# A change to a kernel

A Trainium2 kernel in Tile for eight cores. Each change is traced through the code before it is run; then its result is given, and at the end why.

## The inputs

From the reference program:

~~~python
kernel_name = 'mk_xattn_ffn_d1_seqx_r4_675066'
~~~

The reference program's inputs, by name, type and shape, before any split over the cores:

~~~text
x: bfloat16 [8, 256, 512]
ctx_2048: bfloat16 [8, 256, 512]
L0_xattn_Wq: bfloat16 [512, 512]
L0_xattn_bq: bfloat16 [512]
L0_xattn_Wkv: bfloat16 [512, 1024]
L0_xattn_bkv: bfloat16 [1024]
L0_xattn_Wp: bfloat16 [512, 512]
L0_xattn_bp: bfloat16 [512]
L0_ffn_w_gating: bfloat16 [2, 512, 2048]
L0_ffn_w_linear: bfloat16 [2048, 512]
~~~

## The kernel

This version passes the check below.

~~~python
import math
import concourse.bass as bass
import concourse.masks as masks
from concourse import mybir
DT = mybir.dt
AF = mybir.ActivationFunctionType
ALU = mybir.AluOpType
AX = mybir.AxisListType
BF, F32, F16, I16, U16, U8 = DT.bfloat16, DT.float32, DT.float16, DT.int16, DT.uint16, DT.uint8
LN255 = math.log(255.0)
RND16 = float(2.0**30)
def input_shard_spec():
    c8 = ("core_a", "core_b", "hbm")
    return {
        "x": (c8, None, None),
        "ctx_2048": (c8, None, None),
        "L0_ffn_w_gating": (None, None, c8),
        "L0_ffn_w_linear": (c8, None),
    }
def kernel(tc, ins, outs):
    nc = tc.nc
    out = outs[0]
    x, ctx = ins["x"], ins["ctx_2048"]
    Wq, bq = ins["L0_xattn_Wq"], ins["L0_xattn_bq"]
    Wkv, bkv = ins["L0_xattn_Wkv"], ins["L0_xattn_bkv"]
    Wp, bp = ins["L0_xattn_Wp"], ins["L0_xattn_bp"]
    Wg, Wl = ins["L0_ffn_w_gating"], ins["L0_ffn_w_linear"]
    scale = 1.0 / math.sqrt(32.0)
    with (
        tc.sbuf_pool(name="const", bufs=1) as cp,
        tc.sbuf_pool(name="work", bufs=2) as wp,
        tc.sbuf_pool(name="pp", bufs=3) as p3,
        tc.psum_pool(name="ps", bufs=1) as pp,
    ):
        def ps_s(shape, dtype=F32):
            return pp.tile(shape, dtype, name="ps_s", tag="s", bufs=3)
        def ps_t(shape, dtype=F32):
            return pp.tile(shape, dtype, name="ps_t", tag="t", bufs=1)
        def ps_o(shape, dtype=F32):
            return pp.tile(shape, dtype, name="ps_o", tag="o", bufs=1)
        ctx_sb = cp.tile([128, 2, 512], BF, name="ctx_sb")
        x_sb = cp.tile([128, 2, 512], BF, name="x_sb")
        wk_sb = cp.tile([128, 4, 512], BF, name="wk_sb")
        wv_sb = cp.tile([128, 4, 512], BF, name="wv_sb")
        wq_sb = cp.tile([128, 4, 512], BF, name="wq_sb")
        wp_sb = cp.tile([128, 4, 512], BF, name="wp_sb")
        bkv_sb = cp.tile([1, 1024], BF, name="bkv_sb")
        bq_sb = cp.tile([1, 512], BF, name="bq_sb")
        bp_sb = cp.tile([1, 512], BF, name="bp_sb")
        wgr = cp.tile([128, 2, 4, 256], BF, name="wgr")
        wlr = cp.tile([128, 2, 512], BF, name="wlr")
        nc.sync.dma_start(out=ctx_sb[:], in_=ctx[0].rearrange("(t p) c -> p t c", p=128))
        nc.scalar.dma_start(out=wk_sb[:], in_=Wkv[:, 0:512].rearrange("(a p) c -> p a c", p=128))
        nc.sync.dma_start(out=bkv_sb[:], in_=bkv[None, :])
        nc.sync.dma_start(out=x_sb[:], in_=x[0].rearrange("(t p) c -> p t c", p=128))
        nc.scalar.dma_start(out=wv_sb[:], in_=Wkv[:, 512:1024].rearrange("(a p) c -> p a c", p=128))
        nc.sync.dma_start(out=bq_sb[:], in_=bq[None, :])
        nc.sync.dma_start(out=wq_sb[:], in_=Wq[:, :].rearrange("(a p) c -> p a c", p=128))
        nc.sync.dma_start(out=wp_sb[:], in_=Wp[:, :].rearrange("(a p) c -> p a c", p=128))
        nc.sync.dma_start(out=bp_sb[:], in_=bp[None, :])
        nc.sync.dma_start(out=wgr[:, 0], in_=Wg[0].rearrange("(a p) f -> p a f", p=128))
        nc.sync.dma_start(out=wgr[:, 1], in_=Wg[1].rearrange("(a p) f -> p a f", p=128))
        nc.sync.dma_start(out=wlr[:], in_=Wl[:, :].rearrange("(b p) c -> p b c", p=128))
        idb = cp.tile([128, 128], BF, name="idb")
        masks.make_identity(nc, idb[:])
        idf = cp.tile([128, 128], F32, name="idf")
        masks.make_identity(nc, idf[:])
        ones = cp.tile([1, 256], BF, name="ones")
        nc.vector.memset(ones[:], 1.0)
        mhalf = cp.tile([128, 1], F32, name="mhalf")
        nc.vector.memset(mhalf[:], -0.5)
        qz = cp.tile([128, 4, 4, 256], BF, name="qz")
        nc.vector.memset(qz[:].rearrange("p a b c -> p (a b c)").bitcast(DT.uint32), 0)
        kt = [cp.tile([128, 8, 256], BF, name=f"kt{g}") for g in range(4)]
        vall = cp.tile([128, 8, 2, 512], BF, name="vall")
        vmx_all = cp.tile([128, 8, 4], F32, name="vmx_all")
        wg_all = cp.tile([128, 8, 2048], BF, name="wg_all")
        wl_all = cp.tile([128, 8, 1024], BF, name="wl_all")
        y_all = [cp.tile([128, 8, 512], BF, name=f"y_all{i}") for i in range(2)]
        with tc.collective(
            replica_groups=[list(range(8))],
            shared_outs=[t[:] for t in (*kt, vall, vmx_all, wg_all, wl_all, *y_all)],
            sems=10,
        ) as cc:
            def bcast(dst, src, k):
                inc = cc.remote_dma_broadcast_einops(dst, src, remote_sem=cc.sems[k], repeat="R p f -> S p R f")
                cc.wait_inc(cc.sems[k], inc, acquire=[dst])
            def transpose_tok(src_sb, name):
                dst = cp.tile([128, 4, 256], BF, name=name)
                pt = ps_s([128, 4, 256], BF)
                for t in range(2):
                    for a in range(4):
                        nc.tensor.transpose(pt[:, a, t * 128:(t + 1) * 128], src_sb[:, t, a * 128:(a + 1) * 128], idb[:])
                nc.scalar.copy(dst[:, 0:2], pt[:, 0:2])
                nc.vector.tensor_copy(dst[:, 2:4], pt[:, 2:4])
                return dst
            def proj_tok(aT, w_sb, b_ap, t):
                pt = ps_s([128, 512])
                for a in range(4):
                    nc.tensor.matmul(pt[:], lhsT=aT[:, a, t * 128:(t + 1) * 128], rhs=w_sb[:, a, :], start=(a == 0), stop=False)
                nc.tensor.matmul(pt[:], lhsT=ones[:, 0:128], rhs=b_ap, start=False, stop=True)
                return pt
            def quant_heads(pt, deq, pre, sign):
                mx = wp.tile([128, 16], F32, name="mx")
                nc.vector.tensor_reduce(out=mx[:], in_=pt[:].rearrange("p (h d) -> p h d", d=32), axis=AX.X, op=ALU.max, apply_absolute_value=True)
                s = wp.tile([128, 16], F32, name="s")
                nc.vector.tensor_scalar(out=s[:], in0=mx[:], scalar1=pre / 127.0, scalar2=1e-8, op0=ALU.mult, op1=ALU.max)
                r = wp.tile([128, 16], F32, name="r")
                nc.vector.reciprocal(r[:], s[:])
                if pre != 1.0:
                    nc.vector.tensor_scalar(out=r[:], in0=r[:], scalar1=pre, scalar2=None, op0=ALU.mult)
                if sign != 1.0:
                    nc.vector.tensor_scalar(out=s[:], in0=s[:], scalar1=sign, scalar2=None, op0=ALU.mult)
                qi = wp.tile([128, 512], I16, name="qi")
                nc.vector.tensor_tensor(
                    out=qi[:].rearrange("p (h d) -> p h d", d=32), in0=pt[:].rearrange("p (h d) -> p h d", d=32),
                    in1=r[:].unsqueeze(2).to_broadcast([128, 16, 32]), op=ALU.mult)
                nc.vector.tensor_tensor(
                    out=deq.rearrange("p (h d) -> p h d", d=32), in0=qi[:].rearrange("p (h d) -> p h d", d=32),
                    in1=s[:].unsqueeze(2).to_broadcast([128, 16, 32]), op=ALU.mult)
            ctxT = transpose_tok(ctx_sb, "ctxT")
            kd = cp.tile([128, 2, 512], BF, name="kd")
            for t in range(2):
                quant_heads(proj_tok(ctxT, wk_sb, bkv_sb[:, 0:512], t), kd[:, t, :], 1.0, 1.0)
            ktl = cp.tile([128, 4, 256], BF, name="ktl")
            pk = ps_s([128, 4, 256], BF)
            for g in range(4):
                for t in range(2):
                    nc.tensor.transpose(pk[:, g, t * 128:(t + 1) * 128], kd[:, t, g * 128:(g + 1) * 128], idb[:])
            nc.scalar.copy(ktl[:, 0:2], pk[:, 0:2])
            nc.vector.tensor_copy(ktl[:, 2:4], pk[:, 2:4])
            pv = ps_s([128, 4, 256])
            for g in range(4):
                for a in range(4):
                    nc.tensor.matmul(pv[:, g, :], lhsT=wv_sb[:, a, g * 128:(g + 1) * 128], rhs=ctxT[:, a, :], start=(a == 0), stop=False)
                nc.tensor.matmul(pv[:, g, :], lhsT=bkv_sb[:, 512 + g * 128:512 + (g + 1) * 128], rhs=ones[:, 0:256], start=False, stop=True)
            vmx = cp.tile([128, 4], F32, name="vmx")
            nc.vector.tensor_reduce(out=vmx[:], in_=pv[:], axis=AX.X, op=ALU.max, apply_absolute_value=True)
            bcast(kt[0][:], ktl[:, 0], 0)
            bcast(vmx_all[:], vmx[:], 4)
            bcast(kt[1][:], ktl[:, 1], 1)
            def ln_stats(src):
                st = wp.tile([128, 6], F32, name="st")
                nc.vector.bn_stats(out=st[:], in_=src)
                mv = wp.tile([128, 2], F32, name="mv")
                nc.vector.bn_aggr(out=mv[:], in_=st[:])
                ve = wp.tile([128, 1], F32, name="ve")
                nc.vector.tensor_scalar(out=ve[:], in0=mv[:, 1:2], scalar1=1e-5, scalar2=None, op0=ALU.add)
                rs = wp.tile([128, 1], F32, name="rs")
                nc.gpsimd.tensor_tensor(out=rs[:], in0=ve[:], in1=mhalf[:], op=ALU.pow)
                return mv, rs
            xn = cp.tile([128, 2, 512], BF, name="xn")
            for t in range(2):
                mv, rs = ln_stats(x_sb[:, t, :])
                nc.vector.tensor_scalar(out=xn[:, t, :], in0=x_sb[:, t, :], scalar1=mv[:, 0:1], scalar2=rs[:], op0=ALU.subtract, op1=ALU.mult)
            xT = transpose_tok(xn, "xT")
            qd = cp.tile([128, 2, 512], BF, name="qd")
            for t in range(2):
                quant_heads(proj_tok(xT, wq_sb, bq_sb[:], t), qd[:, t, :], scale, -1.0)
            pq = ps_s([128, 4, 256], BF)
            for g in range(4):
                for t in range(2):
                    nc.tensor.transpose(pq[:, g, t * 128:(t + 1) * 128], qd[:, t, g * 128:(g + 1) * 128], idb[:])
            for j in range(4):
                eng = nc.scalar.copy if j % 2 else nc.vector.tensor_copy
                eng(qz[32 * j:32 * j + 32, :, j, :], pq[32 * j:32 * j + 32, :, :])
            vm = cp.tile([128, 4], F32, name="vm")
            nc.vector.tensor_reduce(out=vm[:], in_=vmx_all[:].rearrange("p r g -> p g r"), axis=AX.X, op=ALU.max)
            vs = cp.tile([128, 4], F32, name="vs")
            nc.vector.tensor_scalar(out=vs[:], in0=vm[:], scalar1=1.0 / 127.0, scalar2=1e-8, op0=ALU.mult, op1=ALU.max)
            vr = cp.tile([128, 4], F32, name="vr")
            nc.vector.reciprocal(vr[:], vs[:])
            vi = cp.tile([128, 4, 256], I16, name="vi")
            vd = cp.tile([128, 4, 256], BF, name="vd")
            for g in range(4):
                nc.scalar.activation(out=vi[:, g], in_=pv[:, g], func=AF.Copy, scale=vr[:, g:g + 1])
            for g in range(4):
                nc.vector.tensor_scalar(out=vd[:, g], in0=vi[:, g], scalar1=vs[:, g:g + 1], scalar2=None, op0=ALU.mult)
            pvt = ps_t([128, 2, 512], BF)
            for t in range(2):
                for g in range(4):
                    nc.tensor.transpose(pvt[:, t, g * 128:(g + 1) * 128], vd[:, g, t * 128:(t + 1) * 128], idb[:])
            vl = cp.tile([128, 2, 512], BF, name="vl")
            nc.scalar.copy(vl[:], pvt[:])
            bcast(vall[:].rearrange("p r t c -> p r (t c)"), vl[:].rearrange("p t c -> p (t c)"), 5)
            bcast(kt[2][:], ktl[:, 2], 2)
            bcast(kt[3][:], ktl[:, 3], 3)
            def e4m3(dst, src, pre=None):
                dh, du = dst.bitcast(F16), dst.bitcast(U16)
                if pre is None:
                    nc.vector.tensor_scalar(out=dh, in0=src, scalar1=2.0**-8, scalar2=None, op0=ALU.mult)
                else:
                    pre(dh)
                nc.vector.tensor_scalar(out=du, in0=du, scalar1=RND16, scalar2=-RND16, op0=ALU.add, op1=ALU.add)
                nc.vector.tensor_scalar(out=dst, in0=dh, scalar1=2.0**8, scalar2=None, op0=ALU.mult)
            wgf, wlf = wgr[:].rearrange("p u a f -> p (u a f)"), wlr[:].rearrange("p b c -> p (b c)")
            e4m3(wgf, wgf)
            e4m3(wlf, wlf)
            bcast(wg_all[:], wgf, 6)
            bcast(wl_all[:], wlf, 7)
            wga = wg_all[:].rearrange("p r (u a f) -> p r u a f", u=2, a=4)
            wla = wl_all[:].rearrange("p r (b c) -> p r b c", b=2)
            for t in range(2):
                o_ps = ps_o([128, 512])
                den = wp.tile([128, 16, 2], F32, name="den")
                for h in range(16):
                    g, j = divmod(h, 4)
                    sh = []
                    pm = p3.tile([128, 2], F32, name="pm")
                    for half in range(2):
                        s_ps = ps_s([128, 1024])
                        for c in range(2):
                            r0 = half * 4 + c * 2
                            nc.tensor.matmul(s_ps[:, c * 512:(c + 1) * 512], lhsT=qz[:, g, j, t * 128:(t + 1) * 128],
                                             rhs=kt[g][:, r0:r0 + 2, :].rearrange("p r k -> p (r k)"), start=True, stop=True)
                        nc.vector.tensor_reduce(out=pm[:, half:half + 1], in_=s_ps[:], axis=AX.X, op=ALU.min)
                        sh.append(s_ps)
                    bias = p3.tile([128, 1], F32, name="bias")
                    nc.vector.tensor_scalar(out=bias[:], in0=pm[:, 0:1], scalar1=pm[:, 1:2], scalar2=LN255, op0=ALU.min, op1=ALU.add)
                    pu = p3.tile([128, 2, 1024], U8, name="pu")
                    for half in range(2):
                        nc.scalar.activation(
                            out=pu[:, half].rearrange("p (k w b) -> p k b w", k=2, b=4),
                            in_=sh[half][:].rearrange("p (k b w) -> p k b w", k=2, b=4),
                            func=AF.Exp, scale=-1.0, bias=bias[:], accum_out=den[:, h, half:half + 1])
                    pt = ps_t([128, 512])
                    puf = pu[:].rearrange("p a k -> p (a k)").bitcast(F32)
                    for c in range(4):
                        nc.tensor.transpose(pt[:, c * 128:(c + 1) * 128], puf[:, c * 128:(c + 1) * 128], idf[:])
                    pw = p3.tile([128, 1024], U16, name="pw")
                    if h % 3 == 2:
                        nc.vector.tensor_copy(pw[:], pt[:].bitcast(U16))
                    else:
                        nc.scalar.copy(pw[:], pt[:].bitcast(U16))
                    pb = p3.tile([128, 4, 128, 4], BF, name="pb")
                    nc.gpsimd.tensor_copy(pb[:].rearrange("p c q b -> p (c q b)"), pw[:].bitcast(U8))
                    for c in range(4):
                        for b in range(4):
                            k = c * 4 + b
                            nc.tensor.matmul(o_ps[:, h * 32:(h + 1) * 32], lhsT=pb[:, c, :, b],
                                             rhs=vall[:, k // 2, k % 2, h * 32:(h + 1) * 32], start=(k == 0), stop=(k == 15))
                dt_ = wp.tile([128, 16], F32, name="dt_")
                nc.vector.tensor_tensor(out=dt_[:], in0=den[:, :, 0], in1=den[:, :, 1], op=ALU.add)
                rd = wp.tile([128, 16], F32, name="rd")
                nc.vector.reciprocal(rd[:], dt_[:])
                on = wp.tile([128, 512], BF, name="on")
                nc.vector.tensor_tensor(out=on[:].rearrange("p (h d) -> p h d", d=32), in0=o_ps[:].rearrange("p (h d) -> p h d", d=32),
                                        in1=rd[:].unsqueeze(2).to_broadcast([128, 16, 32]), op=ALU.mult)
                def tr4(src):
                    ptt = ps_t([128, 4, 128], BF)
                    for a in range(4):
                        nc.tensor.transpose(ptt[:, a], src[:, a * 128:(a + 1) * 128], idb[:])
                    dst = wp.tile([128, 4, 128], BF, name="tr4")
                    nc.vector.tensor_copy(dst[:], ptt[:])
                    return dst
                oT = tr4(on)
                ap_ = ps_t([128, 512])
                for a in range(4):
                    nc.tensor.matmul(ap_[:], lhsT=oT[:, a], rhs=wp_sb[:, a, :], start=(a == 0), stop=False)
                nc.tensor.matmul(ap_[:], lhsT=ones[:, 0:128], rhs=bp_sb[:], start=False, stop=True)
                x1 = wp.tile([128, 512], F32, name="x1")
                nc.vector.tensor_tensor(out=x1[:], in0=ap_[:], in1=x_sb[:, t, :], op=ALU.add)
                mv, rs = ln_stats(x1[:])
                rs8 = wp.tile([128, 1], F32, name="rs8")
                nc.vector.tensor_scalar(out=rs8[:], in0=rs[:], scalar1=2.0**-8, scalar2=None, op0=ALU.mult)
                xq = wp.tile([128, 512], BF, name="xq")
                e4m3(xq[:], None, pre=lambda dst: nc.vector.tensor_scalar(
                    out=dst, in0=x1[:], scalar1=mv[:, 0:1], scalar2=rs8[:], op0=ALU.subtract, op1=ALU.mult))
                x2T = tr4(xq)
                act = wp.tile([128, 16, 128], BF, name="act")
                for f4 in range(4):
                    gp = ps_s([128, 2, 4, 128])
                    for u in range(2):
                        for i in range(4):
                            f = f4 * 4 + i
                            for a in range(4):
                                nc.tensor.matmul(gp[:, u, i, :], lhsT=wga[:, f // 2, u, a, (f % 2) * 128:(f % 2) * 128 + 128],
                                                 rhs=x2T[:, a], start=(a == 0), stop=(a == 3))
                    gl = wp.tile([128, 512], BF, name="gl")
                    nc.scalar.activation(out=gl[:], in_=gp[:, 0].rearrange("p i q -> p (i q)"), func=AF.Gelu_apprx_tanh)
                    e4m3(act[:, f4 * 4:f4 * 4 + 4].rearrange("p i q -> p (i q)"), None, pre=lambda dst: nc.vector.scalar_tensor_tensor(
                        out=dst, in0=gp[:, 1].rearrange("p i q -> p (i q)"), scalar=2.0**-8, in1=gl[:], op0=ALU.mult, op1=ALU.mult))
                yp = ps_o([128, 512])
                for f in range(16):
                    nc.tensor.matmul(yp[:], lhsT=act[:, f], rhs=wla[:, f // 2, f % 2, :], start=(f == 0), stop=(f == 15))
                y = wp.tile([128, 512], BF, name="y")
                nc.vector.tensor_tensor(out=y[:], in0=yp[:], in1=x1[:], op=ALU.add)
                bcast(y_all[t][:], y[:], 8 + t)
                nc.sync.dma_start(out=out[:, t * 128:(t + 1) * 128, :].rearrange("r p c -> p r c"), in_=y_all[t][:])
~~~

## The check

Each version is built for the chip and then run in the instruction-level simulator with its race detector on. The run must end, and the outputs must be finite and agree with the reference within bounds. A version can fail by a data race, a semaphore race, a deadlock, NaN or inf, wrong values, a read of memory that it has not written, or a refusal by the build. The simulator fills memory that was never written with NaN and refuses most reads of bytes that still belong to an earlier tile. Tile gives a tile its slot at its first write; tiles of one tag take their slots in the order in which the code first writes them, while other ready work may be reordered; a deadlock over slots is found when the kernel is built. The race detector takes semaphore waits and drains, with what follows from them, as order. Queue order serves between TensorE's matmuls and transposes, except in the row-tile case below; on another engine it does not order a compute instruction's write after an earlier compute instruction's read, whatever the distance. It also counts as data races, when nothing orders them, two engines on one PSUM bank and 32-partition quadrant, reads included; two matmuls from different row tiles of one tiling mode into one bank and quadrant; and two Pool instructions in which different Q7 cores both read or both write the same 16 partitions, the cores being counted from each operand's start partition. A wait on an engine's compute instruction covers its earlier compute instructions. Most reads of SBUF or PSUM bytes last written under another tensor's name are refused, padding included.

## Change 1, to the kernel above

~~~diff
--- before.py
+++ after.py
@@ -7,6 +7,7 @@
 ALU = mybir.AluOpType
 AX = mybir.AxisListType
 BF, F32, F16, I16, U16, U8 = DT.bfloat16, DT.float32, DT.float16, DT.int16, DT.uint16, DT.uint8
+ET = mybir.EngineType
 LN255 = math.log(255.0)
 RND16 = float(2.0**30)
 def input_shard_spec():
@@ -30,14 +31,7 @@
         tc.sbuf_pool(name="const", bufs=1) as cp,
         tc.sbuf_pool(name="work", bufs=2) as wp,
         tc.sbuf_pool(name="pp", bufs=3) as p3,
-        tc.psum_pool(name="ps", bufs=1) as pp,
     ):
-        def ps_s(shape, dtype=F32):
-            return pp.tile(shape, dtype, name="ps_s", tag="s", bufs=3)
-        def ps_t(shape, dtype=F32):
-            return pp.tile(shape, dtype, name="ps_t", tag="t", bufs=1)
-        def ps_o(shape, dtype=F32):
-            return pp.tile(shape, dtype, name="ps_o", tag="o", bufs=1)
         ctx_sb = cp.tile([128, 2, 512], BF, name="ctx_sb")
         x_sb = cp.tile([128, 2, 512], BF, name="x_sb")
         wk_sb = cp.tile([128, 4, 512], BF, name="wk_sb")
@@ -52,19 +46,17 @@
         nc.sync.dma_start(out=ctx_sb[:], in_=ctx[0].rearrange("(t p) c -> p t c", p=128))
         nc.scalar.dma_start(out=wk_sb[:], in_=Wkv[:, 0:512].rearrange("(a p) c -> p a c", p=128))
         nc.sync.dma_start(out=bkv_sb[:], in_=bkv[None, :])
-        nc.sync.dma_start(out=x_sb[:], in_=x[0].rearrange("(t p) c -> p t c", p=128))
-        nc.scalar.dma_start(out=wv_sb[:], in_=Wkv[:, 512:1024].rearrange("(a p) c -> p a c", p=128))
+        nc.scalar.dma_start(out=x_sb[:], in_=x[0].rearrange("(t p) c -> p t c", p=128))
+        nc.sync.dma_start(out=wv_sb[:], in_=Wkv[:, 512:1024].rearrange("(a p) c -> p a c", p=128))
+        nc.scalar.dma_start(out=wq_sb[:], in_=Wq[:, :].rearrange("(a p) c -> p a c", p=128))
         nc.sync.dma_start(out=bq_sb[:], in_=bq[None, :])
-        nc.sync.dma_start(out=wq_sb[:], in_=Wq[:, :].rearrange("(a p) c -> p a c", p=128))
-        nc.sync.dma_start(out=wp_sb[:], in_=Wp[:, :].rearrange("(a p) c -> p a c", p=128))
-        nc.sync.dma_start(out=bp_sb[:], in_=bp[None, :])
         nc.sync.dma_start(out=wgr[:, 0], in_=Wg[0].rearrange("(a p) f -> p a f", p=128))
         nc.sync.dma_start(out=wgr[:, 1], in_=Wg[1].rearrange("(a p) f -> p a f", p=128))
         nc.sync.dma_start(out=wlr[:], in_=Wl[:, :].rearrange("(b p) c -> p b c", p=128))
+        nc.sync.dma_start(out=wp_sb[:], in_=Wp[:, :].rearrange("(a p) c -> p a c", p=128))
+        nc.sync.dma_start(out=bp_sb[:], in_=bp[None, :])
         idb = cp.tile([128, 128], BF, name="idb")
         masks.make_identity(nc, idb[:])
-        idf = cp.tile([128, 128], F32, name="idf")
-        masks.make_identity(nc, idf[:])
         ones = cp.tile([1, 256], BF, name="ones")
         nc.vector.memset(ones[:], 1.0)
         mhalf = cp.tile([128, 1], F32, name="mhalf")
@@ -76,69 +68,16 @@
         vmx_all = cp.tile([128, 8, 4], F32, name="vmx_all")
         wg_all = cp.tile([128, 8, 2048], BF, name="wg_all")
         wl_all = cp.tile([128, 8, 1024], BF, name="wl_all")
-        y_all = [cp.tile([128, 8, 512], BF, name=f"y_all{i}") for i in range(2)]
+        y_all = [nc.dram_tensor(f"y_all{i}", [8, 128, 512], BF) for i in range(2)]
         with tc.collective(
             replica_groups=[list(range(8))],
-            shared_outs=[t[:] for t in (*kt, vall, vmx_all, wg_all, wl_all, *y_all)],
+            shared_outs=[t[:] for t in (*kt, vall, vmx_all, wg_all, wl_all)] + [t[:, :, :] for t in y_all],
             sems=10,
         ) as cc:
-            def bcast(dst, src, k):
-                inc = cc.remote_dma_broadcast_einops(dst, src, remote_sem=cc.sems[k], repeat="R p f -> S p R f")
-                cc.wait_inc(cc.sems[k], inc, acquire=[dst])
-            def transpose_tok(src_sb, name):
-                dst = cp.tile([128, 4, 256], BF, name=name)
-                pt = ps_s([128, 4, 256], BF)
-                for t in range(2):
-                    for a in range(4):
-                        nc.tensor.transpose(pt[:, a, t * 128:(t + 1) * 128], src_sb[:, t, a * 128:(a + 1) * 128], idb[:])
-                nc.scalar.copy(dst[:, 0:2], pt[:, 0:2])
-                nc.vector.tensor_copy(dst[:, 2:4], pt[:, 2:4])
-                return dst
-            def proj_tok(aT, w_sb, b_ap, t):
-                pt = ps_s([128, 512])
-                for a in range(4):
-                    nc.tensor.matmul(pt[:], lhsT=aT[:, a, t * 128:(t + 1) * 128], rhs=w_sb[:, a, :], start=(a == 0), stop=False)
-                nc.tensor.matmul(pt[:], lhsT=ones[:, 0:128], rhs=b_ap, start=False, stop=True)
-                return pt
-            def quant_heads(pt, deq, pre, sign):
-                mx = wp.tile([128, 16], F32, name="mx")
-                nc.vector.tensor_reduce(out=mx[:], in_=pt[:].rearrange("p (h d) -> p h d", d=32), axis=AX.X, op=ALU.max, apply_absolute_value=True)
-                s = wp.tile([128, 16], F32, name="s")
-                nc.vector.tensor_scalar(out=s[:], in0=mx[:], scalar1=pre / 127.0, scalar2=1e-8, op0=ALU.mult, op1=ALU.max)
-                r = wp.tile([128, 16], F32, name="r")
-                nc.vector.reciprocal(r[:], s[:])
-                if pre != 1.0:
-                    nc.vector.tensor_scalar(out=r[:], in0=r[:], scalar1=pre, scalar2=None, op0=ALU.mult)
-                if sign != 1.0:
-                    nc.vector.tensor_scalar(out=s[:], in0=s[:], scalar1=sign, scalar2=None, op0=ALU.mult)
-                qi = wp.tile([128, 512], I16, name="qi")
-                nc.vector.tensor_tensor(
-                    out=qi[:].rearrange("p (h d) -> p h d", d=32), in0=pt[:].rearrange("p (h d) -> p h d", d=32),
-                    in1=r[:].unsqueeze(2).to_broadcast([128, 16, 32]), op=ALU.mult)
-                nc.vector.tensor_tensor(
-                    out=deq.rearrange("p (h d) -> p h d", d=32), in0=qi[:].rearrange("p (h d) -> p h d", d=32),
-                    in1=s[:].unsqueeze(2).to_broadcast([128, 16, 32]), op=ALU.mult)
-            ctxT = transpose_tok(ctx_sb, "ctxT")
-            kd = cp.tile([128, 2, 512], BF, name="kd")
-            for t in range(2):
-                quant_heads(proj_tok(ctxT, wk_sb, bkv_sb[:, 0:512], t), kd[:, t, :], 1.0, 1.0)
-            ktl = cp.tile([128, 4, 256], BF, name="ktl")
-            pk = ps_s([128, 4, 256], BF)
-            for g in range(4):
-                for t in range(2):
-                    nc.tensor.transpose(pk[:, g, t * 128:(t + 1) * 128], kd[:, t, g * 128:(g + 1) * 128], idb[:])
-            nc.scalar.copy(ktl[:, 0:2], pk[:, 0:2])
-            nc.vector.tensor_copy(ktl[:, 2:4], pk[:, 2:4])
-            pv = ps_s([128, 4, 256])
-            for g in range(4):
-                for a in range(4):
-                    nc.tensor.matmul(pv[:, g, :], lhsT=wv_sb[:, a, g * 128:(g + 1) * 128], rhs=ctxT[:, a, :], start=(a == 0), stop=False)
-                nc.tensor.matmul(pv[:, g, :], lhsT=bkv_sb[:, 512 + g * 128:512 + (g + 1) * 128], rhs=ones[:, 0:256], start=False, stop=True)
-            vmx = cp.tile([128, 4], F32, name="vmx")
-            nc.vector.tensor_reduce(out=vmx[:], in_=pv[:], axis=AX.X, op=ALU.max, apply_absolute_value=True)
-            bcast(kt[0][:], ktl[:, 0], 0)
-            bcast(vmx_all[:], vmx[:], 4)
-            bcast(kt[1][:], ktl[:, 1], 1)
+            arrivals = []
+            def bcast(dst, src, k, pat="R p f -> S p R f"):
+                inc = cc.remote_dma_broadcast_einops(dst, src, remote_sem=cc.sems[k], repeat=pat)
+                arrivals.append(cc.wait_inc(cc.sems[k], inc, acquire=[dst]))
             def ln_stats(src):
                 st = wp.tile([128, 6], F32, name="st")
                 nc.vector.bn_stats(out=st[:], in_=src)
@@ -149,42 +88,6 @@
                 rs = wp.tile([128, 1], F32, name="rs")
                 nc.gpsimd.tensor_tensor(out=rs[:], in0=ve[:], in1=mhalf[:], op=ALU.pow)
                 return mv, rs
-            xn = cp.tile([128, 2, 512], BF, name="xn")
-            for t in range(2):
-                mv, rs = ln_stats(x_sb[:, t, :])
-                nc.vector.tensor_scalar(out=xn[:, t, :], in0=x_sb[:, t, :], scalar1=mv[:, 0:1], scalar2=rs[:], op0=ALU.subtract, op1=ALU.mult)
-            xT = transpose_tok(xn, "xT")
-            qd = cp.tile([128, 2, 512], BF, name="qd")
-            for t in range(2):
-                quant_heads(proj_tok(xT, wq_sb, bq_sb[:], t), qd[:, t, :], scale, -1.0)
-            pq = ps_s([128, 4, 256], BF)
-            for g in range(4):
-                for t in range(2):
-                    nc.tensor.transpose(pq[:, g, t * 128:(t + 1) * 128], qd[:, t, g * 128:(g + 1) * 128], idb[:])
-            for j in range(4):
-                eng = nc.scalar.copy if j % 2 else nc.vector.tensor_copy
-                eng(qz[32 * j:32 * j + 32, :, j, :], pq[32 * j:32 * j + 32, :, :])
-            vm = cp.tile([128, 4], F32, name="vm")
-            nc.vector.tensor_reduce(out=vm[:], in_=vmx_all[:].rearrange("p r g -> p g r"), axis=AX.X, op=ALU.max)
-            vs = cp.tile([128, 4], F32, name="vs")
-            nc.vector.tensor_scalar(out=vs[:], in0=vm[:], scalar1=1.0 / 127.0, scalar2=1e-8, op0=ALU.mult, op1=ALU.max)
-            vr = cp.tile([128, 4], F32, name="vr")
-            nc.vector.reciprocal(vr[:], vs[:])
-            vi = cp.tile([128, 4, 256], I16, name="vi")
-            vd = cp.tile([128, 4, 256], BF, name="vd")
-            for g in range(4):
-                nc.scalar.activation(out=vi[:, g], in_=pv[:, g], func=AF.Copy, scale=vr[:, g:g + 1])
-            for g in range(4):
-                nc.vector.tensor_scalar(out=vd[:, g], in0=vi[:, g], scalar1=vs[:, g:g + 1], scalar2=None, op0=ALU.mult)
-            pvt = ps_t([128, 2, 512], BF)
-            for t in range(2):
-                for g in range(4):
-                    nc.tensor.transpose(pvt[:, t, g * 128:(g + 1) * 128], vd[:, g, t * 128:(t + 1) * 128], idb[:])
-            vl = cp.tile([128, 2, 512], BF, name="vl")
-            nc.scalar.copy(vl[:], pvt[:])
-            bcast(vall[:].rearrange("p r t c -> p r (t c)"), vl[:].rearrange("p t c -> p (t c)"), 5)
-            bcast(kt[2][:], ktl[:, 2], 2)
-            bcast(kt[3][:], ktl[:, 3], 3)
             def e4m3(dst, src, pre=None):
                 dh, du = dst.bitcast(F16), dst.bitcast(U16)
                 if pre is None:
@@ -193,97 +96,200 @@
                     pre(dh)
                 nc.vector.tensor_scalar(out=du, in0=du, scalar1=RND16, scalar2=-RND16, op0=ALU.add, op1=ALU.add)
                 nc.vector.tensor_scalar(out=dst, in0=dh, scalar1=2.0**8, scalar2=None, op0=ALU.mult)
-            wgf, wlf = wgr[:].rearrange("p u a f -> p (u a f)"), wlr[:].rearrange("p b c -> p (b c)")
-            e4m3(wgf, wgf)
-            e4m3(wlf, wlf)
-            bcast(wg_all[:], wgf, 6)
-            bcast(wl_all[:], wlf, 7)
+            with tc.psum_pool(name="pre", bufs=1) as pre:
+                def transpose_tok(src_sb, name):
+                    dst = cp.tile([128, 4, 256], BF, name=name)
+                    pt = pre.tile([128, 4, 256], BF, name="tr", tag="tr", bufs=2)
+                    for t in range(2):
+                        for a in range(4):
+                            nc.tensor.transpose(pt[:, a, t * 128:(t + 1) * 128], src_sb[:, t, a * 128:(a + 1) * 128], idb[:])
+                    nc.scalar.copy(dst[:], pt[:])
+                    return dst
+                def proj_tok(aT, w_sb, b_ap, t):
+                    pt = pre.tile([128, 512], F32, name="proj", tag="proj", bufs=2)
+                    for a in range(4):
+                        nc.tensor.matmul(pt[:], lhsT=aT[:, a, t * 128:(t + 1) * 128], rhs=w_sb[:, a, :], start=(a == 0), stop=False)
+                    nc.tensor.matmul(pt[:], lhsT=ones[:, 0:128], rhs=b_ap, start=False, stop=True)
+                    return pt
+                def quant_heads(pt, deq, pre_, sign):
+                    v3 = "p (h d) -> p h d"
+                    mx = wp.tile([128, 16], F32, name="mx")
+                    nc.vector.tensor_reduce(out=mx[:], in_=pt[:].rearrange(v3, d=32), axis=AX.X, op=ALU.max, apply_absolute_value=True)
+                    s = wp.tile([128, 16], F32, name="s")
+                    nc.vector.tensor_scalar(out=s[:], in0=mx[:], scalar1=1.0 / 127.0, scalar2=1e-8 / pre_, op0=ALU.mult, op1=ALU.max)
+                    r = wp.tile([128, 16], F32, name="r")
+                    nc.vector.reciprocal(r[:], s[:])
+                    if pre_ * sign != 1.0:
+                        nc.vector.tensor_scalar(out=s[:], in0=s[:], scalar1=sign * pre_, scalar2=None, op0=ALU.mult)
+                    qi = wp.tile([128, 512], I16, name="qi")
+                    nc.vector.tensor_tensor(out=qi[:].rearrange(v3, d=32), in0=pt[:].rearrange(v3, d=32),
+                                            in1=r[:].unsqueeze(2).to_broadcast([128, 16, 32]), op=ALU.mult)
+                    nc.vector.tensor_tensor(out=deq.rearrange(v3, d=32), in0=qi[:].rearrange(v3, d=32),
+                                            in1=s[:].unsqueeze(2).to_broadcast([128, 16, 32]), op=ALU.mult)
+                with tc.manual_schedule(engines={ET.PE, ET.DVE, ET.Activation}):
+                    ctxT = transpose_tok(ctx_sb, "ctxT")
+                    kd = cp.tile([128, 2, 512], BF, name="kd")
+                    pks = [proj_tok(ctxT, wk_sb, bkv_sb[:, 0:512], t) for t in range(2)]
+                    xn = cp.tile([128, 2, 512], BF, name="xn")
+                    for t in range(2):
+                        quant_heads(pks[t], kd[:, t, :], 1.0, 1.0)
+                    ktl = cp.tile([128, 4, 256], BF, name="ktl")
+                    pv = pre.tile([128, 4, 256], F32, name="pv")
+                    for g in range(4):
+                        for a in range(4):
+                            nc.tensor.matmul(pv[:, g, :], lhsT=wv_sb[:, a, g * 128:(g + 1) * 128], rhs=ctxT[:, a, :], start=(a == 0), stop=False)
+                        nc.tensor.matmul(pv[:, g, :], lhsT=bkv_sb[:, 512 + g * 128:512 + (g + 1) * 128], rhs=ones[:, 0:256], start=False, stop=True)
+                    pk = pre.tile([128, 4, 256], BF, name="tr", tag="tr", bufs=2)
+                    for t in range(2):
+                        for g in range(4):
+                            nc.tensor.transpose(pk[:, g, t * 128:(t + 1) * 128], kd[:, t, g * 128:(g + 1) * 128], idb[:])
+                    nc.scalar.copy(ktl[:], pk[:])
+                    vmx = cp.tile([128, 4], F32, name="vmx")
+                    nc.vector.tensor_reduce(out=vmx[:], in_=pv[:], axis=AX.X, op=ALU.max, apply_absolute_value=True)
+                    bcast(vmx_all[:], vmx[:], 4)
+                    bcast(kt[0][:], ktl[:, 0], 0)
+                    bcast(kt[1][:], ktl[:, 1], 1)
+                    bcast(kt[2][:], ktl[:, 2], 2)
+                    bcast(kt[3][:], ktl[:, 3], 3)
+                    for t in range(2):
+                        mv, rs = ln_stats(x_sb[:, t, :])
+                        nc.vector.tensor_scalar(out=xn[:, t, :], in0=x_sb[:, t, :], scalar1=mv[:, 0:1], scalar2=rs[:], op0=ALU.subtract, op1=ALU.mult)
+                    xT = transpose_tok(xn, "xT")
+                    qd = cp.tile([128, 2, 512], BF, name="qd")
+                    pqs = [proj_tok(xT, wq_sb, bq_sb[:], t) for t in range(2)]
+                    for t in range(2):
+                        quant_heads(pqs[t], qd[:, t, :], scale, -1.0)
+                    pq = pre.tile([128, 4, 256], BF, name="tr", tag="tr", bufs=2)
+                    for t in range(2):
+                        for g in range(4):
+                            nc.tensor.transpose(pq[:, g, t * 128:(t + 1) * 128], qd[:, t, g * 128:(g + 1) * 128], idb[:])
+                    for j in range(4):
+                        eng = nc.scalar.copy if j % 2 else nc.vector.tensor_copy
+                        eng(qz[32 * j:32 * j + 32, :, j, :], pq[32 * j:32 * j + 32, :, :])
+                    vm = cp.tile([128, 4], F32, name="vm")
+                    nc.vector.tensor_reduce(out=vm[:], in_=vmx_all[:].rearrange("p r g -> p g r"), axis=AX.X, op=ALU.max)
+                    vs = cp.tile([128, 4], F32, name="vs")
+                    nc.vector.tensor_scalar(out=vs[:], in0=vm[:], scalar1=1.0 / 127.0, scalar2=1e-8, op0=ALU.mult, op1=ALU.max)
+                    vr = cp.tile([128, 4], F32, name="vr")
+                    nc.vector.reciprocal(vr[:], vs[:])
+                    vi = cp.tile([128, 4, 256], I16, name="vi")
+                    vd = cp.tile([128, 4, 256], BF, name="vd")
+                    for g in range(4):
+                        nc.scalar.activation(out=vi[:, g], in_=pv[:, g], func=AF.Copy, scale=vr[:, g:g + 1])
+                    for g in range(4):
+                        nc.vector.tensor_scalar(out=vd[:, g], in0=vi[:, g], scalar1=vs[:, g:g + 1], scalar2=None, op0=ALU.mult)
+                    pvt = pre.tile([128, 2, 512], BF, name="tr", tag="tr", bufs=2)
+                    for t in range(2):
+                        for g in range(4):
+                            nc.tensor.transpose(pvt[:, t, g * 128:(g + 1) * 128], vd[:, g, t * 128:(t + 1) * 128], idb[:])
+                    vl = cp.tile([128, 2, 512], BF, name="vl")
+                    nc.scalar.copy(vl[:], pvt[:])
+                    bcast(vall[:].rearrange("p r t c -> p r (t c)"), vl[:].rearrange("p t c -> p (t c)"), 5)
+                    wgf, wlf = wgr[:].rearrange("p u a f -> p (u a f)"), wlr[:].rearrange("p b c -> p (b c)")
+                    e4m3(wgf, wgf)
+                    e4m3(wlf, wlf)
+                    bcast(wg_all[:], wgf, 6)
+                    bcast(wl_all[:], wlf, 7)
             wga = wg_all[:].rearrange("p r (u a f) -> p r u a f", u=2, a=4)
             wla = wl_all[:].rearrange("p r (b c) -> p r b c", b=2)
-            for t in range(2):
-                o_ps = ps_o([128, 512])
-                den = wp.tile([128, 16, 2], F32, name="den")
-                for h in range(16):
-                    g, j = divmod(h, 4)
-                    sh = []
-                    pm = p3.tile([128, 2], F32, name="pm")
-                    for half in range(2):
-                        s_ps = ps_s([128, 1024])
-                        for c in range(2):
-                            r0 = half * 4 + c * 2
-                            nc.tensor.matmul(s_ps[:, c * 512:(c + 1) * 512], lhsT=qz[:, g, j, t * 128:(t + 1) * 128],
-                                             rhs=kt[g][:, r0:r0 + 2, :].rearrange("p r k -> p (r k)"), start=True, stop=True)
-                        nc.vector.tensor_reduce(out=pm[:, half:half + 1], in_=s_ps[:], axis=AX.X, op=ALU.min)
-                        sh.append(s_ps)
-                    bias = p3.tile([128, 1], F32, name="bias")
-                    nc.vector.tensor_scalar(out=bias[:], in0=pm[:, 0:1], scalar1=pm[:, 1:2], scalar2=LN255, op0=ALU.min, op1=ALU.add)
-                    pu = p3.tile([128, 2, 1024], U8, name="pu")
-                    for half in range(2):
-                        nc.scalar.activation(
-                            out=pu[:, half].rearrange("p (k w b) -> p k b w", k=2, b=4),
-                            in_=sh[half][:].rearrange("p (k b w) -> p k b w", k=2, b=4),
-                            func=AF.Exp, scale=-1.0, bias=bias[:], accum_out=den[:, h, half:half + 1])
-                    pt = ps_t([128, 512])
-                    puf = pu[:].rearrange("p a k -> p (a k)").bitcast(F32)
-                    for c in range(4):
-                        nc.tensor.transpose(pt[:, c * 128:(c + 1) * 128], puf[:, c * 128:(c + 1) * 128], idf[:])
-                    pw = p3.tile([128, 1024], U16, name="pw")
-                    if h % 3 == 2:
-                        nc.vector.tensor_copy(pw[:], pt[:].bitcast(U16))
-                    else:
-                        nc.scalar.copy(pw[:], pt[:].bitcast(U16))
-                    pb = p3.tile([128, 4, 128, 4], BF, name="pb")
-                    nc.gpsimd.tensor_copy(pb[:].rearrange("p c q b -> p (c q b)"), pw[:].bitcast(U8))
-                    for c in range(4):
-                        for b in range(4):
-                            k = c * 4 + b
-                            nc.tensor.matmul(o_ps[:, h * 32:(h + 1) * 32], lhsT=pb[:, c, :, b],
+            with tc.psum_pool(name="att", bufs=1, reuse_waits="tile") as pp:
+                ring = pp.tile([128, 7, 512], F32, name="ring")
+                o_ps = pp.tile([128, 512], F32, name="o_ps")
+                nb = [0]
+                def banks(n, lim):
+                    r = [(nb[0] + i) % lim for i in range(n)]
+                    nb[0] = (nb[0] + n) % lim
+                    return r
+                for t in range(2):
+                    lim = 7
+                    den = wp.tile([128, 16, 4], F32, name="den")
+                    nc.gpsimd.memset(den[:], 0.0)
+                    for h in range(16):
+                        g, j = divmod(h, 4)
+                        bk = banks(4, lim)
+                        pm = p3.tile([128, 4], F32, name="pm")
+                        for c in range(4):
+                            nc.tensor.matmul(ring[:, bk[c], :], lhsT=qz[:, g, j, t * 128:(t + 1) * 128],
+                                             rhs=kt[g][:, 2 * c:2 * c + 2, :].rearrange("p r k -> p (r k)"), start=True, stop=True)
+                            nc.vector.tensor_reduce(out=pm[:, c:c + 1], in_=ring[:, bk[c], :], axis=AX.X, op=ALU.min)
+                        mn = p3.tile([128, 1], F32, name="mn")
+                        nc.vector.tensor_reduce(out=mn[:], in_=pm[:], axis=AX.X, op=ALU.min)
+                        bias = p3.tile([128, 1], F32, name="bias")
+                        nc.vector.tensor_scalar(out=bias[:], in0=mn[:], scalar1=LN255, scalar2=None, op0=ALU.add)
+                        pu = p3.tile([128, 8, 128, 2], U8, name="pu", bufs=6)
+                        pieces = [(0, 1), (1, 1), (2, 2)] if bk[3] == bk[2] + 1 else [(0, 1), (1, 2), (3, 1)]
+                        for c, n in pieces:
+                            nc.scalar.activation(
+                                out=pu[:, 2 * c:2 * (c + n)].rearrange("p r w b -> p r b w"),
+                                in_=ring[:, bk[c]:bk[c] + n, :].rearrange("p n (r b w) -> p (n r) b w", r=2, b=2),
+                                func=AF.Exp, scale=-1.0, bias=bias[:], accum_out=den[:, h, c:c + 1])
+                        pT = p3.tile([128, 8, 128], U16, name="pT")
+                        tr = nc.sync.dma_start(out=pT[:], in_=pu[:].rearrange("p r w b -> p (r w b)").bitcast(U16), transpose=True)
+                        if t == 0 and h == 0:
+                            for w in arrivals:
+                                tc.add_manual_dep(tr.ins, w.ins.name, mybir.DependencyInfo(mybir.DependencyClass.Sync, mybir.DependencyReason.DATA), reason="remote writes end before crossbar transposes")
+                        pb = p3.tile([128, 8, 128, 2], BF, name="pb")
+                        nc.gpsimd.tensor_copy(pb[:].rearrange("p r q b -> p (r q b)"), pT[:].rearrange("p r q -> p (r q)").bitcast(U8))
+                        for k in range(16):
+                            nc.tensor.matmul(o_ps[:, h * 32:(h + 1) * 32], lhsT=pb[:, k // 2, :, k % 2],
                                              rhs=vall[:, k // 2, k % 2, h * 32:(h + 1) * 32], start=(k == 0), stop=(k == 15))
-                dt_ = wp.tile([128, 16], F32, name="dt_")
-                nc.vector.tensor_tensor(out=dt_[:], in0=den[:, :, 0], in1=den[:, :, 1], op=ALU.add)
-                rd = wp.tile([128, 16], F32, name="rd")
-                nc.vector.reciprocal(rd[:], dt_[:])
-                on = wp.tile([128, 512], BF, name="on")
-                nc.vector.tensor_tensor(out=on[:].rearrange("p (h d) -> p h d", d=32), in0=o_ps[:].rearrange("p (h d) -> p h d", d=32),
-                                        in1=rd[:].unsqueeze(2).to_broadcast([128, 16, 32]), op=ALU.mult)
-                def tr4(src):
-                    ptt = ps_t([128, 4, 128], BF)
+                    dt_ = wp.tile([128, 16], F32, name="dt_")
+                    nc.vector.tensor_reduce(out=dt_[:], in_=den[:], axis=AX.X, op=ALU.add)
+                    rd = wp.tile([128, 16], F32, name="rd")
+                    nc.vector.reciprocal(rd[:], dt_[:])
+                    on = wp.tile([128, 512], BF, name="on")
+                    nc.vector.tensor_tensor(out=on[:].rearrange("p (h d) -> p h d", d=32), in0=o_ps[:].rearrange("p (h d) -> p h d", d=32),
+                                            in1=rd[:].unsqueeze(2).to_broadcast([128, 16, 32]), op=ALU.mult)
+                    def tr4(src):
+                        (b,) = banks(1, lim)
+                        ptt = ring[:, b, :].bitcast(BF)[:, 0:512].rearrange("p (a q) -> p a q", a=4)
+                        for a in range(4):
+                            nc.tensor.transpose(ptt[:, a], src[:, a * 128:(a + 1) * 128], idb[:])
+                        dst = wp.tile([128, 4, 128], BF, name="tr4")
+                        nc.vector.tensor_copy(dst[:], ptt)
+                        return dst
+                    oT = tr4(on)
+                    (b,) = banks(1, lim)
+                    ap_ = ring[:, b, :]
                     for a in range(4):
-                        nc.tensor.transpose(ptt[:, a], src[:, a * 128:(a + 1) * 128], idb[:])
-                    dst = wp.tile([128, 4, 128], BF, name="tr4")
-                    nc.vector.tensor_copy(dst[:], ptt[:])
-                    return dst
-                oT = tr4(on)
-                ap_ = ps_t([128, 512])
-                for a in range(4):
-                    nc.tensor.matmul(ap_[:], lhsT=oT[:, a], rhs=wp_sb[:, a, :], start=(a == 0), stop=False)
-                nc.tensor.matmul(ap_[:], lhsT=ones[:, 0:128], rhs=bp_sb[:], start=False, stop=True)
-                x1 = wp.tile([128, 512], F32, name="x1")
-                nc.vector.tensor_tensor(out=x1[:], in0=ap_[:], in1=x_sb[:, t, :], op=ALU.add)
-                mv, rs = ln_stats(x1[:])
-                rs8 = wp.tile([128, 1], F32, name="rs8")
-                nc.vector.tensor_scalar(out=rs8[:], in0=rs[:], scalar1=2.0**-8, scalar2=None, op0=ALU.mult)
-                xq = wp.tile([128, 512], BF, name="xq")
-                e4m3(xq[:], None, pre=lambda dst: nc.vector.tensor_scalar(
-                    out=dst, in0=x1[:], scalar1=mv[:, 0:1], scalar2=rs8[:], op0=ALU.subtract, op1=ALU.mult))
-                x2T = tr4(xq)
-                act = wp.tile([128, 16, 128], BF, name="act")
-                for f4 in range(4):
-                    gp = ps_s([128, 2, 4, 128])
-                    for u in range(2):
+                        nc.tensor.matmul(ap_, lhsT=oT[:, a], rhs=wp_sb[:, a, :], start=(a == 0), stop=False)
+                    nc.tensor.matmul(ap_, lhsT=ones[:, 0:128], rhs=bp_sb[:], start=False, stop=True)
+                    x1 = wp.tile([128, 512], F32, name="x1")
+                    nc.vector.tensor_tensor(out=x1[:], in0=ap_, in1=x_sb[:, t, :], op=ALU.add)
+                    mv, rs = ln_stats(x1[:])
+                    rs8 = wp.tile([128, 1], F32, name="rs8")
+                    nc.vector.tensor_scalar(out=rs8[:], in0=rs[:], scalar1=2.0**-8, scalar2=None, op0=ALU.mult)
+                    xq = wp.tile([128, 512], BF, name="xq")
+                    e4m3(xq[:], None, pre=lambda dst: nc.vector.tensor_scalar(
+                        out=dst, in0=x1[:], scalar1=mv[:, 0:1], scalar2=rs8[:], op0=ALU.subtract, op1=ALU.mult))
+                    x2T = tr4(xq)
+                    gsb = wp.tile([128, 2048], BF, name="gsb", bufs=1)
+                    act = wp.tile([128, 16, 128], BF, name="act", bufs=1)
+                    def hidden(u, f4):
+                        (b,) = banks(1, lim)
+                        gp = ring[:, b, :]
                         for i in range(4):
                             f = f4 * 4 + i
                             for a in range(4):
-                                nc.tensor.matmul(gp[:, u, i, :], lhsT=wga[:, f // 2, u, a, (f % 2) * 128:(f % 2) * 128 + 128],
+                                nc.tensor.matmul(gp[:, i * 128:(i + 1) * 128], lhsT=wga[:, f // 2, u, a, (f % 2) * 128:(f % 2) * 128 + 128],
                                                  rhs=x2T[:, a], start=(a == 0), stop=(a == 3))
-                    gl = wp.tile([128, 512], BF, name="gl")
-                    nc.scalar.activation(out=gl[:], in_=gp[:, 0].rearrange("p i q -> p (i q)"), func=AF.Gelu_apprx_tanh)
-                    e4m3(act[:, f4 * 4:f4 * 4 + 4].rearrange("p i q -> p (i q)"), None, pre=lambda dst: nc.vector.scalar_tensor_tensor(
-                        out=dst, in0=gp[:, 1].rearrange("p i q -> p (i q)"), scalar=2.0**-8, in1=gl[:], op0=ALU.mult, op1=ALU.mult))
-                yp = ps_o([128, 512])
-                for f in range(16):
-                    nc.tensor.matmul(yp[:], lhsT=act[:, f], rhs=wla[:, f // 2, f % 2, :], start=(f == 0), stop=(f == 15))
-                y = wp.tile([128, 512], BF, name="y")
-                nc.vector.tensor_tensor(out=y[:], in0=yp[:], in1=x1[:], op=ALU.add)
-                bcast(y_all[t][:], y[:], 8 + t)
-                nc.sync.dma_start(out=out[:, t * 128:(t + 1) * 128, :].rearrange("r p c -> p r c"), in_=y_all[t][:])
+                        return gp
+                    if t == 0:
+                        for f4 in range(4):
+                            nc.scalar.copy(gsb[:, f4 * 512:(f4 + 1) * 512], hidden(0, f4))
+                        nc.scalar.activation(out=gsb[:], in_=gsb[:], func=AF.Gelu_apprx_tanh)
+                    for f4 in range(4):
+                        gl = gsb[:, f4 * 512:(f4 + 1) * 512]
+                        if t == 1:
+                            nc.scalar.activation(out=gl, in_=hidden(0, f4), func=AF.Gelu_apprx_tanh)
+                        up = hidden(1, f4)
+                        e4m3(act[:, f4 * 4:f4 * 4 + 4].rearrange("p i q -> p (i q)"), None, pre=lambda dst: nc.vector.scalar_tensor_tensor(
+                            out=dst, in0=up, scalar=2.0**-8, in1=gl, op0=ALU.mult, op1=ALU.mult))
+                    (b,) = banks(1, lim)
+                    yp = ring[:, b, :]
+                    for f in range(16):
+                        nc.tensor.matmul(yp, lhsT=act[:, f], rhs=wla[:, f // 2, f % 2, :], start=(f == 0), stop=(f == 15))
+                    y = wp.tile([128, 512], BF, name="y")
+                    nc.vector.tensor_tensor(out=y[:], in0=yp, in1=x1[:], op=ALU.add)
+                    bcast(y_all[t][:, :, :], y[:], 8 + t, "R p f -> S R p f")
+                    nc.sync.dma_start(out=out[:, t * 128:(t + 1) * 128, :], in_=y_all[t][:, :, :])
~~~

### Trace

1. The diff in order.
   - `ET = mybir.EngineType` is a new name.
   - The PSUM pool `ps` with tags s, t, o goes. Pools `pre` and `att` come later.
   - The loads change queue and order. `idf` goes.
   - `y_all` becomes two DRAM tensors [8,128,512], listed in `shared_outs`.
   - `bcast` takes a pattern and keeps what `wait_inc` returns in `arrivals`.
   - The prologue moves into `pre` (tags tr, proj, and pv) under `tc.manual_schedule` for three engines. `quant_heads` changes its scale arithmetic.
   - The main loop uses `ring` [128,7,512] and `o_ps`, with `banks()` numbering, `den` with four columns, an exponential in three pieces, and a crossbar transpose by DMA.
   - The FFN uses `gsb` and single-bank tiles. The output is read from DRAM.

2. Loads. Each destination is still written once by one DMA, and every reader names the same tile. `idf` was read only by the removed fp32 transposes. Nothing else reads it, so this closes.

3. PSUM space in `pre`. `tr` is [128,4,256] BF, 2 KiB or one bank, times 2. `proj` is one bank times 2. `pv` is 4 KiB, two banks. The total is 6 of 8. In `att`, `ring` takes 7×2 KiB and `o_ps` takes 2 KiB, which is exactly 8 banks after `pre` has closed. The old-tile waits come from the pool, with `reuse_waits="tile"`. The builder's handling of that option is not printed.

4. Can the fixed order on PE, DVE and ACT deadlock over slots? First writes of `tr` are ctxT, pk, xT, pq, pvt.
   - pk takes slot 1. xT reuses slot 0 after `nc.scalar.copy(dst[:], pt[:])`, which stands earlier on ACT.
   - pq reuses pk's slot after the copy to `ktl`. pvt reuses xT's slot after its copy.
   - `proj`: pks[0] and pks[1] take both slots, both `quant_heads` calls follow, and only later does pqs write.
   - `vm` waits for `vmx_all` from the peers. Every core sends `vmx` from a DVE reduce earlier in its own order, so the cross-core wait has no cycle.

   Every release precedes its reuse in program order, so no cycle forms.

5. Engines sharing a PSUM bank. In the copies of `pq`, j even goes to DVE and j odd to ACT, at partitions 32j. These are distinct quadrants, and the PSUM page of the Trainium skill says different quadrants of a bank do not collide. `pv` is read by DVE (`vmx`) and later by ACT, whose scale `vr` descends from `vmx` through the broadcast. That is ordered.

6. `quant_heads` arithmetic. Before: s = max(mx·pre/127, 1e-8), r = pre/s, then s times sign. After: s0 = max(mx/127, 1e-8/pre), r = 1/s0, s = s0·sign·pre. Since s0·pre equals the old s, r and s match. For K, `pre_ * sign` is 1.0 and the extra multiply is skipped, correctly.

7. Bank numbering. With lim 7, h=0 gets 0,1,2,3; h=1 gets 4,5,6,0; h=2 gets 1,2,3,4; h=3 gets 5,6,0,1; h=4 gets 2,3,4,5; h=5 gets 6,0,1,2; h=6 gets 3,4,5,6; then it repeats. The two-bank piece needs neighbouring banks.
   - For h=1, bk[3]=0 and bk[2]+1=7, so pieces (0,1),(1,2),(3,1) take bank 4, banks 5–6, bank 0.
   - For h=3, bk[3]=1 equals bk[2]+1, so the pieces take 5, 6, and 0–1.
   - For h=5 they take 6, 0, and 1–2.

   All slices are contiguous. h=15 has the start of h=1, since seven heads consume 28 banks, and behaves alike. In t=1 the start differs, but the only possible wrap still falls inside one of these cases.

8. Does `den` leave a column unwritten? Pieces write columns 0,1,2 or 0,1,3. `nc.gpsimd.memset(den[:], 0.0)` writes all four first, so the remaining column is 0 and the sum over X is right. The ACT accumulator writes overlap the memset in one tile, so Tile orders them.

9. Key order. Rank 2c+r, half b, token w goes to pu[q, r, w, b]. As U16, element r·128+w holds halves b=0,1 as bytes. After the transpose pT[w, r, q] holds that pair, and the U8 copy gives pb[w, r, q, b]. The matmul for k uses pb[:, k//2, :, k%2] with `vall[:, k // 2, k % 2, ...]`, which is rank and half in agreement. Three-dimensional `pT` as a transpose destination matches 8 blocks of 128×128 by bytes: 2048 per partition on each side.

10. Is the transpose legal? The DMA page of the Trainium skill asks for HWDGE, a 2-byte element, an SBUF destination, and partitions a multiple of 16. SP, U16, SBUF and 128 satisfy these. All transposes sit on one queue, so there are not two streams.

11. Remote writes beside transposes. At h=0, t=0 the added dependencies cover the eight arrivals of sems 0–7. Those waits depend on prologue sends, none of which needs a transpose DMA, so no cycle appears. The send of `y_all[0]` may meet t=1 transposes. Tile serializes transposes against remote sends, and receipt from a peer is a chip hazard, not an ordering cycle in this program. Whether `wait_inc` returns an object with `.ins` is not printed.

12. Ring dependencies. A score matmul into bank 0 for h=1 must follow the h=0 exponential reading bank 0. Both name `ring`, and tracking is by bank within the tensor, so that read-to-write order gets a semaphore. `tr4` writes BF into 1 KiB of a bank and reads exactly [128,4,128] back. A later matmul starts with start=True. `o_ps` keeps the earlier scheme: one head's start clears the bank's bits, finished columns included, leaving their data. At t=1 its first write follows the `on` read.

13. FFN. `gsb` and `act` have bufs=1, so t=1 waits for t=0's readers, which depend on nothing of t=1. At t=0 the gate is rounded to BF before Gelu, a small change. `up` and `gl` are captured by a lambda that runs at once. Each `hidden` takes one bank and runs i groups sequentially, each complete before the next start.

14. SBUF. `y_all` frees 16 KiB, `act` 4, `gl` 2. `pu` adds 6 and `gsb` 4. The footprint shrinks.

15. Output. Sent y [128,512] goes to [8,128,512] under "R p f -> S R p f". `acquire=[dst]` precedes the store, which reads the same DRAM tensor, and `out` has the same [8,128,512] layout. The peers' writes use distinct R. Sems 8 and 9 are used once each.

16. The forecast is a pass. The riskiest new access is the two-bank exponential read over a wrapping ring, closed by the test `bk[3] == bk[2] + 1`. The remaining doubt is builder behaviour: DRAM shared outputs, `reuse_waits`, and the 3-D transpose destination.

Verdict before the run: it passes the check (chance of passing: 72 in 100).

### Result

The version passed the check.

## Why change 1 passed

A near version failed with a data race:

~~~text
   bass_rust.RaceCondition: Serialization hazard on a cycle of SEngines: remote DMAs cross links from each SEngine to the next, all can be in flight at once, and on at least one SEngine one of them (A) ends, writing SBUF while a crossbar transpose of its destination core can be in flight, and the next (B) starts while a transpose of its sender can. Only the links on the cycle are listed, as kind (chip's routing id, SEngine)>(chip's routing id, SEngine).
   core 6 > core 2: I-1161 (complete once core 2's semaphore $109 >= 10) over D2d (0, 0)>(0, 3); A: transpose I-679 (complete once core 2's semaphore $118 >= 48)
[cut]
~~~

From that version to this one:

~~~diff
--- before.py
+++ after.py
@@ -69,13 +69,13 @@
         wg_all = cp.tile([128, 8, 2048], BF, name="wg_all")
         wl_all = cp.tile([128, 8, 1024], BF, name="wl_all")
-        y_all = [cp.tile([128, 8, 512], BF, name=f"y_all{i}") for i in range(2)]
+        y_all = [nc.dram_tensor(f"y_all{i}", [8, 128, 512], BF) for i in range(2)]
         with tc.collective(
             replica_groups=[list(range(8))],
-            shared_outs=[t[:] for t in (*kt, vall, vmx_all, wg_all, wl_all, *y_all)],
+            shared_outs=[t[:] for t in (*kt, vall, vmx_all, wg_all, wl_all)] + [t[:, :, :] for t in y_all],
             sems=10,
         ) as cc:
             arrivals = []
-            def bcast(dst, src, k):
-                inc = cc.remote_dma_broadcast_einops(dst, src, remote_sem=cc.sems[k], repeat="R p f -> S p R f")
+            def bcast(dst, src, k, pat="R p f -> S p R f"):
+                inc = cc.remote_dma_broadcast_einops(dst, src, remote_sem=cc.sems[k], repeat=pat)
                 arrivals.append(cc.wait_inc(cc.sems[k], inc, acquire=[dst]))
             def ln_stats(src):
@@ -292,4 +292,4 @@
                     y = wp.tile([128, 512], BF, name="y")
                     nc.vector.tensor_tensor(out=y[:], in0=yp, in1=x1[:], op=ALU.add)
-                    bcast(y_all[t][:], y[:], 8 + t)
-                    nc.sync.dma_start(out=out[:, t * 128:(t + 1) * 128, :].rearrange("r p c -> p r c"), in_=y_all[t][:])
+                    bcast(y_all[t][:, :, :], y[:], 8 + t, "R p f -> S R p f")
+                    nc.sync.dma_start(out=out[:, t * 128:(t + 1) * 128, :], in_=y_all[t][:, :, :])
~~~

The place most likely to break is the `y` broadcast beside the crossbar transposes. The loop over `arrivals` at `t == 0 and h == 0` covers only this core's prologue arrivals. Cores are not in step, so a peer's `y` can land while this core is still transposing.

The near version sent `y` into SBUF tiles, `y_all[t][:]`. Its run was refused over a cycle of SEngines: core 6 > core 2, I-1161, ending beside transpose I-679 of core 2. I-1161, the write that ends in SBUF, is a `y` push: the prologue pushes into SBUF stand unchanged in the version that passed, and the differing lines move only the destination of `y`. The message's rule needs one write on the cycle that ends "writing SBUF" while its destination core can transpose. The Trainium skill's page on debugging hangs gives the same condition, and counts a remote DMA into HBM as only the semaphore write that ends it.

Here `nc.dram_tensor(f"y_all{i}", [8, 128, 512], BF)` makes the destination DRAM, so no late remote write ends in SBUF and that clause has nothing to meet. The pattern "R p f -> S R p f" and the store from `y_all[t][:, :, :]` follow the new layout.

The same page also names a cycle of cores, for which semaphore writes suffice. The run did not report one, and the printed lines do not show why. Behaviour on a chip: not run.

The trace in hindsight. The forecast was right, but the deciding risk was closed by a wrong cause. Step 11 says "receipt from a peer is a chip hazard, not an ordering cycle in this program". In the near version the detector refused a cycle that rests on such a receipt into SBUF; what closes it is the DRAM destination, which step 15 noticed only as layout. Step 11's "may meet t=1 transposes" holds for the sender, whose t=0 transposes end before its `y` exists, but it leaves out the receiver: nothing holds a peer's `y_all[0]` until this core's t=0 transposes end. Step 16's "riskiest new access is the two-bank exponential read" is false; the `y` send was riskier. Its "remaining doubt is builder behaviour" is false too, since the race detector's rule on remote writes beside transposes was still open. The bank numbers, 6 of 8 and 8 of 8 banks, eight arrivals and 2048 bytes recount correctly. The result settles the open doubts on `.ins`, `reuse_waits`, DRAM shared outputs and the 3-D transpose destination as far as build and simulator go.

To carry over. When crossbar transposes are added to a kernel with remote broadcasts, check for every broadcast whether it can land while any receiving core, possibly running behind, still transposes, and whether its destination is SBUF or HBM. Waits on earlier arrivals do not cover later sends.
